# A change to a kernel

A Trainium2 kernel in raw Bass for eight cores. Each change is traced through the code before it is run; then its result is given, and at the end why.

## The inputs

From the reference program:

~~~python
kernel_name = 'mk_perceiver_d1_seqx_r2_5f099f'
~~~

The reference program's inputs, by name, type and shape, before any split over the cores:

~~~text
x: float32 [32, 64, 512]
ctx_512: float32 [32, 512, 256]
L0_xattn_Wq: float32 [512, 512]
L0_xattn_bq: float32 [512]
L0_xattn_Wk: float32 [256, 512]
L0_xattn_bk: float32 [512]
L0_xattn_Wv: float32 [256, 512]
L0_xattn_bv: float32 [512]
L0_attn_Wq: float32 [512, 512]
L0_attn_bq: float32 [512]
L0_attn_gq: float32 [512]
L0_attn_betaq: float32 [512]
L0_attn_Wk: float32 [512, 512]
L0_attn_bk: float32 [512]
L0_attn_gk: float32 [512]
L0_attn_betak: float32 [512]
L0_attn_Wv: float32 [512, 512]
L0_attn_bv: float32 [512]
L0_attn_gv: float32 [512]
L0_attn_betav: float32 [512]
L0_attn_Wfq: float32 [512, 512]
L0_attn_bfq: float32 [512]
L0_attn_Wfk: float32 [512, 512]
L0_attn_bfk: float32 [512]
L0_attn_ga: float32 [512]
L0_attn_ba: float32 [512]
L0_attn_W1: float32 [512, 2048]
L0_attn_b1: float32 [2048]
L0_attn_W2: float32 [2048, 512]
L0_attn_b2: float32 [512]
L0_ffn_gate_w: float32 [512, 8]
L0_ffn_experts: float32 [8, 512, 512]
~~~

## The kernel

This version passes the check below. Parts that the changes do not touch are left out, as marked.

~~~python
import concourse.bass as bass
from concourse import mybir
from contextlib import ExitStack
CORES = 8
B, NQ, D = 32, 64, 512
BC = B // CORES
NK, KD = 512, 256
H, DH = 16, 32
MLP = 2048
E, SLOTS = 8, 8
P = 128
TOK = BC * NQ
T = TOK // P
BPT = P // NQ
DC, CC, KC = D // P, KD // P, NK // P
HC = P // DH
KVW = P + HC
ROWB = BC * HC
LN_EPS, GATE_MIN, DEN_EPS = 1e-5, 1e-6, 1e-6
SINKHORN_ROUNDS = 8
BS = BPT * SLOTS
R = T * E
UNIT = 1024
STAGES, RING = 8, 8
LAG = 3
U_XQ, U_XK, U_XV, U_Q, U_K, U_V, U_FQ, U_FK, U_MLP = 0, 2, 3, 4, 6, 8, 10, 12, 14
MLP_UNITS = MLP // 256
# ... lines 28 to 30 left out
MLP_ORDER = _order
U_W1 = [U_MLP + MLP_ORDER.index(("w1", u)) for u in range(MLP_UNITS)]
U_W2 = [U_MLP + MLP_ORDER.index(("w2", u)) for u in range(MLP_UNITS)]
EARLY = 3
SKEW = 4
U_EXP = U_MLP + 2 * MLP_UNITS
GATHERED = 5
DENSE = E - GATHERED
U_GATHERED = U_EXP + 2 * DENSE
UNITS = U_EXP + 2 * E
ROUTED = GATHERED * BS
WHOLE = 4
PARTED = GATHERED - WHOLE
PIECES = WHOLE // PARTED
WIDTH = D // PIECES
EXPERT_ORDER = [(e, t) for t in range(T) for e in range(DENSE)]
ADD_ORDER = [EXPERT_ORDER.index((e, t)) for e in range(DENSE) for t in range(T)]
CONST_COLS = {}
# ... lines 49 to 54 left out
CONST_WIDTH = _at
LATE = CONST_COLS["off_batch"][0]
ROWS = ["gq", "betaq", "gk", "betak", "gv", "betav", "ga", "ba"]
ROWED = "qkvo"
BIASES = ["x_bv", "bq", "bk", "bv", "bfk", "b2"]
COLS = ["x_bq", "x_bk", "bfq", "bfk"]
COL_WIDTH = len(COLS) * DC + MLP // P + DC * E
QUADS = 4
POOL_UNITS = {0, 2, 3, 4, 5, 6, 8, 9, 10, 11, 12, 17, 18, 19} | {u for u in range(20, U_EXP) if u % 3 == 2}
BORROWED = (U_EXP, U_EXP + 1)
NATIVE = frozenset(U_W1[:EARLY])
LOADED = list(range(U_FQ)) + [U_FK, U_FK + 1, U_FQ, U_FQ + 1] + list(range(U_MLP, U_GATHERED))
SPLIT = [u for u in LOADED if u not in NATIVE]
RINGED = [u for u in SPLIT if u not in BORROWED]
FINISHED = list(range(U_FQ)) + [U_FQ, U_FQ + 1, U_FK, U_FK + 1] + list(range(U_MLP, U_GATHERED))
def slot_of(u):
    return RINGED.index(u) % RING
def freed_by(u):
    if u in BORROWED:
        return U_FK + 1
    n = RINGED.index(u)
    return RINGED[n - RING] if n >= RING else -1
def finished(u):
    return FINISHED.index(u) + 1
def splittable(done):
    if done < U_W1[EARLY]:
        return max(STAGES + done, STAGES + U_FK + 1)
    return max(u for u in range(U_GATHERED) if all(freed_by(v) <= done for v in SPLIT if v <= u))
def split_upto(u):
    return SPLIT[:SPLIT.index(u) + 1]
def stage_slot(n):
    return n % STAGES
def in_stage(u):
    return stage_slot(SPLIT.index(u))
def second_half(j):
    return stage_slot(len(SPLIT) + j)
def build(nc, d, out):
# ... lines 92 to 95 left out
    ALU = mybir.AluOpType
    ACT = mybir.ActivationFunctionType
    AX = mybir.AxisListType.X
    PARTS = ((0, 0), (0, 1), (1, 0))
    ctx = ExitStack()
    with ctx:
        def sb(name, shape, dt=fp32):
            return ctx.enter_context(nc.sbuf_tensor(name, shape, dt))
        def sem(name):
            return ctx.enter_context(nc.semaphore(name))
# ... lines 106 to 121 left out
        stage = sb("stage", [P, STAGES, UNIT])
        ring = sb("ring", [P, RING, 2, UNIT], f32r)
        xT = sb("xT", [P, 2, DC, TOK], f32r)
        G_SLOTS = 4
# ... lines 126 to 133 left out
        HALF = BC * NK * CC
        ctxs = area[:, 0:HALF].rearrange("p (b k c) -> p b k c", b=BC, k=KC)
        ctxT = area[:, HALF:2 * HALF].rearrange("p (c b k) -> p c b k", c=CC, b=BC)
        W = T * D
        at = [0]
        def place(width):
            at[0] += width
            return area[:, at[0] - width:at[0]]
# ... lines 142 to 148 left out
        DENSE_PRODUCTS = DENSE * T
        KEPT = DENSE_PRODUCTS - 4
# ... lines 151 to 156 left out
        pk = place(W).rearrange("p (t f) -> p t f", t=T)
# ... lines 158 to 163 left out
        s0kv = place(BC * DC * HC).rearrange("p (b c h) -> p b c h", b=BC, c=DC)
        aT = sb("aT", [P, CC * TOK])
        o32 = aT[:, :].rearrange("p (t c) -> p t c", t=T)
        aT = aT[:, :].rearrange("p (c q) -> p c q", c=CC)
        minus_half = sb("minus_half", [P, 1])
        amax = sb("amax", [P, T, 1])
        abias = sb("abias", [P, T])
        lsum = sb("lsum", [P, T])
        rl = sb("rl", [P, T])
        probe = sb("probe", [P, DC, BC])
        pm = sb("pm", [P, T, DC, DH])
        phi0 = sb("phi0", [P, DC])
        zero_key = sb("zero_key", [P, DC, HC])
        lneg = sb("lneg", [P, T, 2])
        lsm = sb("lsm", [P, T, 4])
        s0in = sb("s0in", [P, T, BPT * DC])
        den = sb("den", [P, T, DC, HC])
        gates_pad = sb("gates_pad", [P, DH])
        gates = gates_pad[:, 0:R]
        RB = BPT * DH
# ... lines 184 to 195 left out
        def native(u):
            return (g32.rearrange("p s f q -> p (s f q)"), spare, spare_T)[U_W1.index(u)]
        def half(u, w):
            if u in BORROWED:
                return (qT, kT)[u - U_EXP][:, w].rearrange("p c q -> p (c q)")
            return ring[:, slot_of(u), w, :]
        gate_of = sb("gate_of", [P, R])
        NORMS = ["x", "x1", "q", "k", "v", "o", "y"]
# ... lines 204 to 206 left out
        rstd = {n: sb("rstd_" + n, [P, T]) for n in NORMS}
        banks = ctx.enter_context(nc.psum_tensor("banks", [P, 8, 512], fp32))
        col_inv = banks[:, 1, 2 * R:3 * R]
        row_sum = banks[:, 1, 3 * R:3 * R + T]
        XT_BANKS = {"x": (2, 3), "x1": (2, 3), "o": (6, 4), "y": (6, 7)}
        XT_NTH = {"x": 0, "x1": 1, "o": 2, "y": 3}
        GATE_BANK = 0
        RAW_BANK = 1
        S0_BANKS = (5, 1)
        s0_of = [banks[:, b, 2:3] for b in S0_BANKS]
        XQ_BANKS, XK_BANKS = (0, 1, 6, 7), slice(2, 4)
        Q_BANKS, K_BANKS, V_BANKS = (0, 4), (1, 5), (6, 2)
        QT_BANKS, KT_BANKS = (7, 3), (0, 4)
        LOGIT_BANKS, FK_BANKS = QT_BANKS, K_BANKS
        FQ_BANKS = (5, 4)
        KV_PAIRS = ((0, 6), (2, 4))
        ND_PAIRS = (0, 2)
        ON_BANKS = (7, 5)
        H1_BANKS = (0, 1, 7, 5)
        EXPERT_BANKS = (4, 5, 6, 7)
        GATHER_BANKS, ROUTED_BANKS, WON_BANK = (0, 2), (3, 0), 1
        SCATTERS = [(0, 0, PIECES), (1, 0, PIECES // 2), (1, PIECES // 2, PIECES)]
        def piece(n):
            return slice(n * WIDTH, (n + 1) * WIDTH)
        def scattered(t, a, b):
            return banks[:, t * PIECES + a:t * PIECES + b, 0:WIDTH]
        def bank(k):
            return banks[:, k, :]
        def two_banks(k):
            return banks[:, k:k + 2, 0:2 * KVW].rearrange("p a (k w) -> p a k w", k=2)
        def split(ap, n):
            return ap.rearrange("p (a b) -> p a b", a=n)
        def bc(ap, n, shape):
            return ap.unsqueeze(n).broadcast_to(shape)
        def chunks(ap):
            return split(ap, 2)
        def logits_of(t):
            b = bank(LOGIT_BANKS[t])
            return b[:, 0:P], b[:, P:P + 1]
        def scores_of(t):
            b = bank(LOGIT_BANKS[t])
            return b[:, 2 * P:2 * P + H], b[:, 3 * P:3 * P + BPT * DC]
        def q_bank(f):
            return bank(XQ_BANKS[f])[:, 0:TOK]
        def tile_cols(t):
            return slice(t * P, (t + 1) * P)
# ... lines 253 to 259 left out
        first_high, hi_split = sem("first_high"), sem("hi_split")
# ... lines 261 to 266 left out
        dve_chain, pool_chain = sem("dve_chain"), sem("pool_chain")
# ... lines 268 to 279 left out
        QT_mm, QT_hi, QT_lo = sem("QT_mm"), sem("QT_hi"), sem("QT_lo")
# ... lines 281 to 283 left out
        tanh_k, pk_ready = sem("tanh_k"), sem("pk_ready")
# ... lines 285 to 293 left out
        won_zeroed, chosen_ready, won_ready, won_mm, wonT_ready = (
            sem(n) for n in ("won_zeroed", "chosen_ready", "won_ready", "won_mm", "wonT_ready"))
        gather_mm, routedT_ready, routed_mm, routed_ready, scatter_mm = (
            sem(n) for n in ("gather_mm", "routedT_ready", "routed_mm", "routed_ready", "scatter_mm"))
        def wait_low(eng, u):
            on_pool = u in POOL_UNITS
            eng.wait_ge(lo_pool if on_pool else lo_dve, len([v for v in split_upto(u) if (v in POOL_UNITS) == on_pool]))
        def wait_high(eng, u):
            if u == U_XQ:
                eng.wait_ge(first_high, 1)
            else:
                eng.wait_ge(hi_split, len(split_upto(u)) - 1)
        def wait_unit(eng, u):
            if u in NATIVE:
                eng.wait_ge(in_native, 16 * (U_W1.index(u) + 1))
            else:
                eng.wait_ge(in_unit[in_stage(u)], 16 * (SPLIT.index(u) // STAGES + 1))
        NTH = {"x_v": 1, "q": 2, "k": 3, "v": 4, "fk": 5, "w2": 6, "experts": 7}
        LAST_UNIT = {"x_v": U_XV, "q": U_Q + 1, "k": U_K + 1, "v": U_V + 1, "fk": U_FK + 1, "w2": U_EXP - 1}
        def wait_tile(eng, n, t):
            if t == 0:
                eng.wait_ge(tile0_mm, NTH[n])
            else:
                eng.wait_ge(unit_mm, finished(LAST_UNIT[n]))
        def whole(i, j):
            if i == 0:
                return rows[:, 2 * j:2 * j + 2, :] if j < WHOLE else held[:, j - WHOLE]
            return split(stage[:, second_half(j), :], 2)
        def wait_expert(eng, e, t):
            if t == 0:
                eng.wait_ge(tile0_mm, NTH["experts"] + e)
            else:
                eng.wait_ge(unit_mm, U_EXP + 2 * (e + 1))
        def low(eng, u):
            wait_high(eng, u)
            return eng.tensor_tensor(half(u, 1), stage[:, in_stage(u), :], half(u, 0).bitcast(fp32), ALU.subtract)
        block = ctx.enter_context(nc.Block())
        @block.sync
        def _(sp):
            def unit(u):
                if u in NATIVE:
                    if u == U_W1[0]:
                        sp.wait_ge(pT_mm, T)
                        sp.wait_ge(pv_mm, T)
                    sp.dma_start(native(u), d["weights"][u]).then_inc(in_native, 16)
                else:
                    n = SPLIT.index(u)
                    if n >= STAGES:
                        wait_low(sp, SPLIT[n - STAGES])
                    sp.dma_start(stage[:, in_stage(u), :], d["weights"][u]).then_inc(in_unit[in_stage(u)], 16)
            sp.dma_start(res[:, 0, :], d["x"][0]).then_inc(in_x[0], 16)
            sp.dma_start(res[:, 1, :], d["x"][1]).then_inc(in_x[1], 16)
# ... lines 346 to 352 left out
            for t in range(T):
                part = slice(t * HALF // T, (t + 1) * HALF // T)
                sp.dma_start(area[:, part], d["ctx"][:, part]).then_inc(in_ctx[t], 16)
                if t == 0:
                    sp.dma_start(cst[:, P:LATE], d["consts"][:, P:LATE]).then_inc(in_const, 16)
# ... lines 358 to 378 left out
            for n, (t, a, b) in enumerate(SCATTERS):
                part = slice(a * WIDTH, b * WIDTH)
                sp.wait_ge(x3_ready, n + 1)
                sp.dma_start(out[t][:, part], res[:, t, part]).then_inc(out_done, 16)
            sp.wait_ge(out_done, 16 * len(SCATTERS))
        @block.gpsimd
        def _(pool):
            count = [0]
            def edge(ins):
                ins.then_inc(pool_chain, 1)
                count[0] += 1
                return count[0]
            def rsqrt(n, t):
                pool.wait_ge(mv_ready[n], t + 1)
                pool.tensor_tensor(rstd[n][:, t:t + 1], mv[n][:, t, 1:2], minus_half[:, :], ALU.pow)\
                    .then_inc(rstd_ready[n], 1)
            done = [0]
            def lows(upto):
                for u in split_upto(upto)[done[0]:]:
                    if u in POOL_UNITS:
                        low(pool, u).then_inc(lo_pool, 1)
                done[0] = len(split_upto(upto))
            def quads():
                pool.wait_ge(in_const, 16)
                for q in range(QUADS):
                    pool.tensor_scalar(quad_of[:, q, :], c["ones"], c["block_mask"][:, P + q:P + q + 1], None, ALU.mult)\
                        .then_inc(quads_ready, 1)
            def add_norm(t):
                pool.wait_ge(norm_ready["x1"], t + 1)
                pool.tensor_tensor(res[:, t, :], res[:, t, :], xn[:, t, :], ALU.add).then_inc(xn_added[t], 1)
            v = edge(pool.memset(minus_half[:, :], -0.5))
            pool.memset(pm[:, :, :, :], 0.0).then_inc(zeroed, 1)
            pool.wait_ge(pool_chain, v)
            for t in range(T):
                rsqrt("x", t)
            lows(0)
            pool.wait_ge(vec_high, 1)
            pool.tensor_tensor(bk_pair[:, :, 1], col["x_bk"], bk_pair[:, :, 0].bitcast(fp32), ALU.subtract).then_inc(vec_pairs, 1)
            lows(3)
            quads()
            lows(4)
            rsqrt("x1", 0)
            lows(6)
            rsqrt("x1", 1)
            pool.wait_ge(pv_mm, T)
            pool.memset(sv[:, :, :, P:KVW], 1.0).then_inc(ones_set, 1)
            def residual(t):
                pool.wait_ge(norm_ready["o"], t + 1)
                pool.wait_ge(xn_added[t], 1)
                pool.tensor_tensor(res[:, t, :], res[:, t, :], on[:, t, :], ALU.add).then_inc(res_ready, 1)
            rsqrt("q", 0)
            lows(8)
            rsqrt("k", 0)
# ... lines 432 to 453 left out
        def _(act):
            done = [0]
            def highs(upto):
                upto = split_upto(min(upto, U_GATHERED - 1))[1:]
                for u in upto[done[0]:]:
                    wait_unit(act, u)
                    if freed_by(u) >= 0:
                        act.wait_ge(unit_mm, finished(freed_by(u)))
                    act.copy(half(u, 0), stage[:, in_stage(u), :]).then_inc(hi_split, 1)
                done[0] = max(done[0], len(upto))
            def high_halves(dst, t, bk, mm, nth, ready):
                act.wait_ge(mm, nth)
                for i in range(2):
                    act.copy(dst[:, 0, 2 * i:2 * i + 2, tile_cols(t)], split(bank(bk), DC)[:, 2 * i:2 * i + 2, :])\
                        .then_inc(ready, 1)
            def norm_high(n, t):
                high_halves(xT, t, XT_BANKS[n][t], xT_mm, XT_NTH[n] * T + t + 1, xT_hi)
            norm_high("x", 0)
            norm_high("x", 1)
            highs(1)
            act.wait_ge(in_cols, 16)
            act.copy(bk_pair[:, :, 0], col["x_bk"]).then_inc(vec_high, 1)
            highs(2)
            for u in range(2):
                act.wait_ge(unit_mm, U_XQ + u + 1)
                for o in range(2):
                    f = 2 * u + o
                    act.activation(qT[:, 0, f, :], q_bank(f), ACT.Identity,
                                   bias=col["x_bq"][:, f:f + 1]).then_inc(qT_hi, 1)
            act.activation(phi0[:, :], col["bfk"], ACT.Tanh).then_inc(tanh_0, 1)
            act.wait_ge(unit_mm, U_XK + 1)
            act.copy(aT, banks[:, XK_BANKS, 0:TOK]).then_inc(aT_ready, 1)
            def cross_probs(t):
                act.wait_ge(abias_ready, t + 1)
                act.activation(probs[:, t, :], bank(6 + t), ACT.Exp, bias=abias[:, t:t + 1],
                               accum_out=lsum[:, t:t + 1]).then_inc(probs_ready, 1)
            def probs_copy(t):
                act.wait_ge(pT_mm, t + 1)
                act.copy(pT[:, t], split(bank(2 + t), KC)).then_inc(pT_ready, 1)
            def attended_copy(t):
                act.wait_ge(pv_mm, t + 1)
                act.wait_ge(rl_ready, t + 1)
                act.activation(o32[:, t, :], bank(t)[:, 0:KD], ACT.Copy, scale=rl[:, t:t + 1]).then_inc(o_ready, 1)
            def attended_high(t):
                act.wait_ge(oT_mm, t + 1)
                act.copy(oT[:, 0, :, tile_cols(t)], split(bank(2 + t)[:, 0:CC * P], CC)).then_inc(oT_hi, 1)
            highs(3)
            cross_probs(0)
# ... lines 502 to 519 left out
            def queries_high(t):
                high_halves(qT, t, QT_BANKS[t], QT_mm, t + 1, QT_hi)
            def keys_high(t):
                high_halves(kT, t, KT_BANKS[t], KT_mm, t + 1, KT_hi)
            def probe_exp(t):
                act.wait_ge(lm_ready, t + 1)
                lw, s0_exp = logits_of(t)
                act.activation(lw, lw, ACT.Exp, bias=lneg[:, t, 1:2], accum_out=lsm[:, t, 0:1])
                act.activation(s0_exp, lneg[:, t, 1:2], ACT.Exp).then_inc(exp_ready, 1)
            def key_features(t):
                wait_tile(act, "fk", t)
                act.activation(pk[:, t, :], bank(FK_BANKS[t]), ACT.Tanh).then_inc(tanh_k, 1)
            def query_features(u):
                act.wait_ge(unit_mm, finished(U_FQ + u))
                halves = chunks(bank(FQ_BANKS[u]))
                for o in range(2):
                    f = 2 * u + o
                    ins = act.activation(halves[:, o, :], halves[:, o, :], ACT.Tanh, bias=col["bfq"][:, f:f + 1])
                ins.then_inc(tanh_q, 1)
                act.wait_ge(tanh_q, u + 1)
                act.activation(pqT[:, 2 * u:2 * u + 2, :], halves, ACT.Identity, bias=1.0).then_inc(pq_ready, 1)
            def second_blocks(t):
                act.wait_ge(kv_mm, t + 1)
                for h in range(HC):
                    act.activation(kv[:, t * BPT + 1, :, h * DH:(h + 1) * DH].rearrange("p (a k) w -> p a k w", a=2),
                                   two_banks(KV_PAIRS[t][1])[:, :, :, h * DH:(h + 1) * DH], ACT.Copy,
                                   scale=c["block_mask"][:, P + h:P + h + 1]).then_inc(kv_block, 1)
            def attended_T(t):
                act.wait_ge(xn_added[t], 1)
                act.wait_ge(xT_mm, XT_NTH["o"] * T + t + 1)
                for i in range(2):
                    act.copy(raw_T[:, t, 2 * i:2 * i + 2], split(bank(XT_BANKS["o"][t]), DC)[:, 2 * i:2 * i + 2]).then_inc(a32_ready, 1)
            queries_high(0)
            highs(12)
# ... lines 554 to 585 left out
            def raw_copy(t):
                act.wait_ge(raw_mm, t + 1)
                act.copy(raw_T[:, t], split(bank(RAW_BANK), DC)).then_inc(raw_ready, 1)
# ... lines 589 to 593 left out
            def keep(n):
                e, t = EXPERT_ORDER[n]
                wait_expert(act, e, t)
                act.copy(kept[:, n, :], bank(EXPERT_BANKS[n % len(EXPERT_BANKS)])).then_inc(kept_ready, 1)
# ... lines 598 to 608 left out
        def _(dve):
            count = [0]
            def edge(ins):
                ins.then_inc(dve_chain, 1)
                count[0] += 1
                return count[0]
            def after(v):
                dve.wait_ge(dve_chain, v)
            done = [0]
            def lows(upto):
                upto = split_upto(min(upto, U_GATHERED - 1))
                for u in upto[done[0]:]:
                    if u not in POOL_UNITS:
                        low(dve, u).then_inc(lo_dve, 1)
                done[0] = max(done[0], len(upto))
            def stats(n, t, ap):
                after(edge(dve.bn_stats(bn[n][:, t, 0:6], ap)))
                dve.bn_aggr(mv[n][:, t, :], bn[n][:, t, :]).then_inc(mv_ready[n], 1)
            def norm(n, t, out_, in_):
                dve.wait_ge(rstd_ready[n], t + 1)
                dve.tensor_scalar(out_, in_, mv[n][:, t, 0:1], rstd[n][:, t:t + 1], ALU.subtract, ALU.mult)\
                    .then_inc(norm_ready[n], 1)
            def like(vector, ap):
                return split(vector, DC) if len(ap.shape) == 3 else vector
            def centre(n, t, out_, in_, gain):
                dve.wait_ge(in_rows[n], 16)
                dve.wait_ge(mv_ready[n], t + 1)
                return edge(dve.scalar_tensor_tensor(out_, in_, mv[n][:, t, 0:1], like(row[gain], in_), ALU.subtract, ALU.mult))
            def scale(n, t, out_, in_, shift, centred):
                after(centred)
                dve.wait_ge(rstd_ready[n], t + 1)
                dve.scalar_tensor_tensor(out_, in_, rstd[n][:, t:t + 1], like(row[shift], in_), ALU.mult, ALU.add)\
                    .then_inc(norm_ready[n], 1)
            def low_halves(dst, t, bk, hi, nth, ready):
                dve.wait_ge(hi, 2 * nth + 2)
                for i in range(2):
                    dve.tensor_tensor(dst[:, 1, 2 * i:2 * i + 2, tile_cols(t)], split(bank(bk), DC)[:, 2 * i:2 * i + 2, :],
                                      dst[:, 0, 2 * i:2 * i + 2, tile_cols(t)].bitcast(fp32), ALU.subtract)\
                        .then_inc(ready, 1)
            def norm_low(n, t):
                low_halves(xT, t, XT_BANKS[n][t], xT_hi, XT_NTH[n] * T + t, xT_lo)
            dve.memset(idle[:, :], 0.0).then_inc(idle_ready, 1)
            dve.memset(gates_pad[:, :], 0.0)
            dve.memset(bn_all[:, :, :, 6:8], 0.0)
            after(edge(dve.memset(bn_all[:, :, :, 8:9], D * LN_EPS)))
            for t in range(T):
                dve.wait_ge(in_x[t], 16)
                stats("x", t, res[:, t, :])
            for t in range(T):
                norm("x", t, xn[:, t, :], res[:, t, :])
            wait_unit(dve, U_XQ)
            dve.tensor_copy(half(U_XQ, 0), stage[:, in_stage(U_XQ), :]).then_inc(first_high, 1)
            norm_low("x", 0)
            norm_low("x", 1)
            lows(2)
            for f in range(DC):
                dve.wait_ge(qT_hi, f + 1)
                dve.scalar_tensor_tensor(qT[:, 1, f, :], q_bank(f),
                                         col["x_bq"][:, f:f + 1], qT[:, 0, f, :].bitcast(fp32),
                                         ALU.add, ALU.subtract).then_inc(qT_lo, 1)
            for t in range(T):
                if t == 0:
                    dve.wait_ge(s0_mm, 1)
                    dve.tensor_reduce(s0_of[0], bank(S0_BANKS[0])[:, 0:2], AX, ALU.add).then_inc(s0_ready, 1)
                dve.wait_ge(sc_mm, t + 1)
                max_done = edge(dve.tensor_reduce(amax[:, t, 0:1], bank(6 + t), AX, ALU.max))
                if t == 1:
                    dve.wait_ge(s0_mm, 2)
                    dve.tensor_reduce(s0_of[1], bank(S0_BANKS[1])[:, 0:2], AX, ALU.add).then_inc(s0_ready, 1)
                after(max_done)
                dve.wait_ge(s0_ready, t + 1)
                dve.scalar_tensor_tensor(abias[:, t:t + 1], amax[:, t, 0:1], s0_of[t], s0_of[t],
                                         ALU.add, ALU.subtract, reverse1=True).then_inc(abias_ready, 1)
            for t in range(T):
                dve.wait_ge(probs_ready, t + 1)
# ... lines 684 to 690 left out
            def attended_low(t):
                dve.wait_ge(oT_hi, t + 1)
                dve.tensor_tensor(oT[:, 1, :, tile_cols(t)], split(bank(2 + t)[:, 0:CC * P], CC),
                                  oT[:, 0, :, tile_cols(t)].bitcast(fp32), ALU.subtract).then_inc(oT_lo, 1)
            for i in range(2):
                dve.wait_ge(bias_high, i + 1)
                part = slice(i * D, (i + 1) * D)
                dve.scalar_tensor_tensor(bias[:, part], bias_raw[:, part], c["bias_low"], bias[:, part].bitcast(fp32),
                                         ALU.mult, ALU.add).then_inc(bias_ready, 1)
                if i == 0:
                    attended_low(0)
# ... lines 702 to 704 left out
            attended_low(1)
            dve.wait_ge(norm_ready["x1"], 1)
            dve.tensor_tensor(res[:, 0, :], bank(4), xn[:, 0, :], ALU.add).then_inc(xn_added[0], 1)
            norm_low("x1", 0)
            wait_tile(dve, "x_v", 1)
            dve.tensor_tensor(res[:, 1, :], bank(5), res[:, 1, :], ALU.add).then_inc(x1_ready, 1)
            dve.wait_ge(x1_ready, 1)
            stats("x1", 1, res[:, 1, :])
            norm("x1", 1, xn[:, 1, :], res[:, 1, :])
            lows(7)
            PROJ_BANKS = {"q": Q_BANKS, "k": K_BANKS, "v": V_BANKS}
            def project(n, t):
                wait_tile(dve, n, t)
                stats(n, t, bank(PROJ_BANKS[n][t]))
            def queries(t):
                b = bank(Q_BANKS[t])
                scale("q", t, qn[:, t, :], b, "betaq", centre("q", t, b, b, "gq"))
            def keys(t):
                b = bank(K_BANKS[t])
                scale("k", t, kn[:, t, :], b, "betak", centre("k", t, b, b, "gk"))
            def values(t):
                b = split(bank(V_BANKS[t]), DC)
                scale("v", t, sv[:, t, :, 0:P], b, "betav", centre("v", t, b, b, "gv"))
            def queries_low(t):
                low_halves(qT, t, QT_BANKS[t], QT_hi, t, QT_lo)
            def keys_low(t):
                low_halves(kT, t, KT_BANKS[t], KT_hi, t, KT_lo)
            def probes(t):
                pairs = slice(t * BPT, (t + 1) * BPT)
                dve.wait_ge(QT_mm, t + 1)
                v = edge(dve.tensor_reduce(probe[:, :, pairs], bank(QT_BANKS[t]).rearrange("p (c b q) -> p c b q", c=DC, b=BPT),
                                           AX, ALU.add))
                dve.wait_ge(zeroed, 1)
                after(v)
                dve.tensor_tensor(pm[:, t, :, t * BPT * HC:(t + 1) * BPT * HC].rearrange("p c (b h) -> p c b h", b=BPT),
                                  bc(probe[:, :, pairs], 3, [P, DC, BPT, HC]),
                                  c["probe_mask"].unsqueeze(1).unsqueeze(1).broadcast_to([P, DC, BPT, HC]), ALU.mult)\
                    .then_inc(pm_ready, 1)
            def probe_max(t):
                lw, _ = logits_of(t)
                dve.wait_ge(in_late, 16)
                dve.wait_ge(lg_mm, t + 1)
                after(edge(dve.tensor_tensor(lw, lw, c["off_batch"][:, tile_cols(t)], ALU.add)))
                after(edge(dve.tensor_reduce(lneg[:, t, 0:1], lw, AX, ALU.max)))
                dve.tensor_scalar(lneg[:, t, 1:2], lneg[:, t, 0:1], 0.0, -1.0, ALU.max, ALU.mult).then_inc(lm_ready, 1)
            def probe_scores(t):
                lw, s0_exp = logits_of(t)
                dve.wait_ge(exp_ready, t + 1)
                after(edge(dve.tensor_tensor(lsm[:, t, 2:3], lsm[:, t, 0:1], s0_exp, ALU.add)))
                after(edge(dve.reciprocal(lsm[:, t, 3:4], lsm[:, t, 2:3])))
                dve.tensor_scalar(lm[:, tile_cols(t)], lw, lsm[:, t, 3:4], None, ALU.mult)
                mine = slice(t * BPT * DC, (t + 1) * BPT * DC)
                dve.scalar_tensor_tensor(s0in[:, t, :], s0_exp.broadcast_to([P, BPT * DC]), lsm[:, t, 3:4],
                                         c["row_is_bc"][:, mine], ALU.mult, ALU.mult).then_inc(score_ready, 1)
            def weighted_keys(t):
                score, by_batch = scores_of(t)
                dve.wait_ge(ex_mm, t + 1)
                after(zk_done)
                s0_done = edge(dve.tensor_tensor(
                    s0kv[:, t * BPT:(t + 1) * BPT], bc(by_batch.rearrange("p (b c) -> p b c", b=BPT), 3, [P, BPT, DC, HC]),
                    zero_key[:, :, :].unsqueeze(1).broadcast_to([P, BPT, DC, HC]), ALU.mult))
                dve.wait_ge(tanh_k, t + 1)
                by_head = pk[:, t, :].rearrange("p (h e) -> p h e", h=H)
                dve.scalar_tensor_tensor(by_head, by_head, 1.0, bc(score, 2, [P, H, DH]), ALU.add, ALU.mult).then_inc(pk_ready, 1)
                return s0_done
            def blocks(t, s0_done):
                dve.wait_ge(kv_mm, t + 1)
                after(s0_done)
                for bt in range(BPT):
                    first = 0 if bt == 0 else P
                    if bt == 1:
                        dve.wait_ge(kv_block, HC * (t + 1))
                    found = two_banks(KV_PAIRS[t][bt])
                    sums = found[:, :, :, P:KVW]
                    after(edge(dve.tensor_tensor(sums, sums, s0kv[:, t * BPT + bt].rearrange("p (a k) h -> p a k h", a=2), ALU.add)))
                    dve.tensor_tensor(
                        kv[:, t * BPT + bt, :, first:KVW].rearrange("p (a k) w -> p a k w", a=2), found[:, :, :, first:KVW],
                        c["block_mask"][:, first:KVW].unsqueeze(1).unsqueeze(1).broadcast_to([P, 2, 2, KVW - first]), ALU.mult)\
                        .then_inc(kv_ready, 1)
            def products(t):
                return two_banks(ND_PAIRS[t])
            def inverses(t):
                dve.wait_ge(nd_mm, t + 1)
                after(edge(dve.tensor_scalar(den[:, t, :, :].rearrange("p (a k) h -> p a k h", a=2),
                                             products(t)[:, :, :, P:KVW], DEN_EPS, None, ALU.add)))
                return edge(dve.reciprocal(den[:, t, :, :], den[:, t, :, :]))
            def attended(t):
                after(inverses(t))
                for a in range(2):
                    v = edge(dve.tensor_tensor(
                        bank(ON_BANKS[t])[:, a * 256:(a + 1) * 256].rearrange("p (k h e) -> p k h e", k=2, h=HC),
                        products(t)[:, a, :, 0:P].rearrange("p k (h e) -> p k h e", h=HC),
                        bc(den[:, t, 2 * a:2 * a + 2, :], 3, [P, 2, HC, DH]), ALU.mult))
                after(v)
                stats("o", t, bank(ON_BANKS[t]))
            def attended_centre(t):
                return centre("o", t, bank(ON_BANKS[t]), bank(ON_BANKS[t]), "ga")
            def attended_scale(t, centred):
                scale("o", t, on[:, t, :], bank(ON_BANKS[t]), "ba", centred)
# ... lines 804 to 847 left out
            def x2(t):
                wait_tile(dve, "w2", t)
                dve.wait_ge(res_ready, t + 1)
                dve.tensor_tensor(res[:, t, :], bank(2 + t), res[:, t, :], ALU.add).then_inc(x2_ready, 1)
                dve.wait_ge(x2_ready, t + 1)
                stats("y", t, res[:, t, :])
            def y_norm(t):
                norm("y", t, y[:, t, :], res[:, t, :])
            def gate_mean(t):
                dve.wait_ge(rstd_ready["y"], t + 1)
                dve.tensor_scalar(mean_part[:, t, :], gate_sum[:, :], mv["y"][:, t, 0:1], rstd["y"][:, t:t + 1], ALU.mult, ALU.mult)\
                    .then_inc(mean_ready, 1)
            def gate_values(t):
                dve.wait_ge(mean_ready, t + 1)
                dve.wait_ge(gl_mm, t + 1)
                return edge(dve.scalar_tensor_tensor(gates[:, t * E:(t + 1) * E], bank(GATE_BANK)[:, t * E:(t + 1) * E],
                                                     rstd["y"][:, t:t + 1], mean_part[:, t, :], ALU.mult, ALU.subtract))
# ... lines 865 to 938 left out
        def _(pe):
            ident = c["ident"]
            def keep_clock(n, bk=7):
                for _ in range(n):
                    pe.matmul(bank(bk), idle[:, 0:P], idle[:, :], start=True, stop=True)
            def transposes(bk, in_, n):
                for k in range(n):
                    ins = pe.transpose(bank(bk)[:, k * P:(k + 1) * P], in_(k), ident)
                return ins
            BY_OUTPUT = [(o, part, k) for o in range(2) for part in PARTS for k in range(DC)]
            BY_PART = [(o, part, k) for part in PARTS for o in range(2) for k in range(DC)]
            BY_INPUT = [(o, part, 2 * i + k) for i in range(2) for o in range(2) for part in PARTS for k in range(2)]
            def chunks_of(bk):
                return [bank(bk)[:, o * TOK:(o + 1) * TOK] for o in range(2)]
# ... lines 953 to 967 left out
            def add_bias(out_, n, first=True):
                i = BIASES.index(n)
                at, q = i // QUADS * D, i % QUADS
                pe.wait_ge(bias_ready, i // QUADS + 1)
                pe.wait_ge(quads_ready, q + 1)
                pe.matmul(out_, quad_of[:, q, :], bias[:, at:at + D], start=first, stop=False)
            def moving(u, out_, x, first=False, last=True, between=lambda k: None, ready=lambda l: None):
                wait_high(pe, u)
                for n, (w, l) in enumerate(PARTS):
                    if w == 0:
                        ready(l)
                    else:
                        wait_low(pe, u)
                    for k in range(2):
                        ins = pe.matmul(out_, x(l, k), half(u, w)[:, k * D:(k + 1) * D],
                                        start=(first and k == 0 and n == 0), stop=(last and k == 1 and n == len(PARTS) - 1))
                        between(2 * n + k)
                return ins
            def projection(u, t, bks, xT_, bias_=None, ready=lambda l, i: None, between=lambda: None, within=lambda k: None):
                if bias_ is not None:
                    add_bias(bank(bks[t]), bias_)
                for i in range(2):
                    ins = moving(u + i, bank(bks[t]), lambda l, k: xT_[:, l, 2 * i + k, tile_cols(t)], last=(i == 1),
                                 ready=lambda l: ready(l, i), between=lambda k: within(6 * i + k))
                    if t == T - 1:
                        ins.then_inc(unit_mm, 1)
                    if i == 0:
                        between()
                if t == 0:
                    ins.then_inc(tile0_mm, 1)
            def norm_transposes(n, t, bk, src, mm):
                pe.wait_ge(norm_ready[n], t + 1)
                transposes(bk, lambda k: src[:, t, k * P:(k + 1) * P], DC).then_inc(mm, 1)
            def x_transposes(n, t, src):
                norm_transposes(n, t, XT_BANKS[n][t], src, xT_mm)
            def half_ready(n, t, i, l=1):
                pe.wait_ge(xT_lo if l == 1 else xT_hi, 2 * (XT_NTH[n] * T + t) + i + 1)
            def both_ready(n):
                def ready(l, k):
                    if k % 2 == 0:
                        half_ready(n, T - 1, k // 2, l)
                return ready
            pe.wait_ge(idle_ready, 1)
            def load_up(n, bk=7):
                for _ in range(n):
                    pe.matmul(bank(bk), res[:, 0, 0:P], res[:, 0, :], start=True, stop=True)
# ... lines 1014 to 1021 left out
            for u in range(2):
                stationary(U_XQ + u, [q_bank(2 * u + o) for o in range(2)], xT, both_ready("x") if u == 0 else lambda l, k: None,
                           BY_PART if u == 0 else BY_OUTPUT)
            def by_key_bias(t):
                for k in range(DC):
                    for l in range(2):
                        ins = pe.matmul(bank(S0_BANKS[t])[:, 0:2], qT[:, l, k, tile_cols(t)], bk_pair[:, k, :],
                                        start=(k == 0 and l == 0), stop=(k == DC - 1 and l == 1))
                ins.then_inc(s0_mm, 1)
            stationary(U_XK, [banks[:, XK_BANKS][:, o, 0:TOK] for o in range(2)], qT, lambda l, k: pe.wait_ge((qT_hi, qT_lo)[l], k + 1), BY_INPUT)
            pe.wait_ge(vec_pairs, 1)
            by_key_bias(0)
            pe.wait_ge(in_ctxT, 16)
            pe.wait_ge(aT_ready, 1)
            for t in range(T):
                for k in range(CC):
                    for bt in range(BPT):
                        b = t * BPT + bt
                        ins = pe.matmul(bank(6 + t)[bt * NQ:(bt + 1) * NQ, :], aT[:, k, b * NQ:(b + 1) * NQ], ctxT[:, k, b, :],
                                        start=(k == 0), stop=(k == CC - 1))
                ins.then_inc(sc_mm, 1)
            by_key_bias(1)
            def probs_transposes(t):
                pe.wait_ge(probs_ready, t + 1)
                transposes(2 + t, lambda k: probs[:, t, k * P:(k + 1) * P], KC).then_inc(pT_mm, 1)
            def probs_context(t, chunks=range(KC)):
                pe.wait_ge(in_ctx[t], 16)
                pe.wait_ge(pT_ready, t + 1)
                for k in chunks:
                    for bt in range(BPT):
                        ins = pe.matmul(bank(t)[bt * NQ:(bt + 1) * NQ, 0:KD], pT[:, t, k, bt * NQ:(bt + 1) * NQ],
                                        ctxs[:, t * BPT + bt, k, :], start=(k == 0), stop=(k == KC - 1))
                if k == KC - 1:
                    ins.then_inc(pv_mm, 1)
            def attended_transposes(t):
                pe.wait_ge(o_ready, t + 1)
                transposes(2 + t, lambda k: o32[:, t, k * P:(k + 1) * P], CC).then_inc(oT_mm, 1)
            def attended_values(t):
                moving(U_XV, bank(4 + t), lambda l, k: oT[:, l, k, tile_cols(t)],
                       ready=lambda l: pe.wait_ge((oT_hi, oT_lo)[l], t + 1))\
                    .then_inc(unit_mm if t == T - 1 else tile0_mm, 1)
            probs_transposes(0)
            probs_context(0)
            probs_transposes(1)
            add_bias(bank(4), "x_bv", first=False)
            attended_transposes(0)
            add_bias(bank(5), "x_bv")
            probs_context(1, range(KC // 2))
            attended_values(0)
            probs_context(1, range(KC // 2, KC))
            add_bias(bank(Q_BANKS[0]), "bq")
            attended_transposes(1)
# ... lines 1074 to 1079 left out
            def query_transposes(t):
                norm_transposes("q", t, QT_BANKS[t], qn, QT_mm)
            def key_transposes(t):
                norm_transposes("k", t, KT_BANKS[t], kn, KT_mm)
            def probe_logits(t):
                pe.wait_ge(pm_ready, t + 1)
                pe.wait_ge(KT_lo, 2 * (t + 1))
                lw, _ = logits_of(t)
                for l in range(2):
                    for k in range(DC):
                        ins = pe.matmul(lw[k * DH:(k + 1) * DH, :], pm[:, t, k, :], kT[:, l, k, tile_cols(t)].bitcast(fp32),
                                        start=(l == 0), stop=(l == 1))
                ins.then_inc(lg_mm, 1)
            def token_scores(t):
                pe.wait_ge(score_ready, t + 1)
                score, by_batch = scores_of(t)
                pe.matmul(score, lm[:, tile_cols(t)], c["head_of_row"], start=True, stop=True)
                pe.matmul(by_batch, c["row_to_feature"], s0in[:, t, :], start=True, stop=True).then_inc(ex_mm, 1)
            def key_features(t, within=lambda k: None):
                if t == 1:
                    pe.wait_ge(pq_ready, 1)
                projection(U_FK, t, FK_BANKS, kT, "bfk", ready=lambda l, i: pe.wait_ge((KT_hi, KT_lo)[l], 2 * t + i + 1),
                           within=within)
            def query_features(u):
                if u == 1:
                    pe.wait_ge(KT_lo, 2 * T)
                stationary(U_FQ + u, chunks_of(FQ_BANKS[u]), qT, lambda l, k: pe.wait_ge((QT_hi, QT_lo)[l], 2 + k // 2 + 1))
            def keys_by_values(t):
                pe.wait_ge(ones_set, 1)
                pe.wait_ge(norm_ready["v"], t + 1)
                pe.wait_ge(pk_ready, t + 1)
                if t == 1:
                    pe.wait_ge(pq_ready, 2)
                for k in range(DC):
                    for bt in range(BPT):
                        ins = pe.matmul(bank(KV_PAIRS[t][bt] + k // 2)[:, (k % 2) * KVW:(k % 2 + 1) * KVW],
                                        pk[bt * NQ:(bt + 1) * NQ, t, k * P:(k + 1) * P], sv[bt * NQ:(bt + 1) * NQ, t, k, :],
                                        start=True, stop=True)
                ins.then_inc(kv_mm, 1)
            def by_queries(t, u):
                pe.wait_ge(pq_ready, u + 1)
                pe.wait_ge(kv_ready, BPT * (t + 1))
                pe.wait_ge(kv_block, HC * (t + 1))
                for k in range(2 * u, 2 * u + 2):
                    for bt in range(BPT):
                        b = t * BPT + bt
                        ins = pe.matmul(bank(ND_PAIRS[t] + k // 2)[bt * NQ:(bt + 1) * NQ, (k % 2) * KVW:(k % 2 + 1) * KVW],
                                        pqT[:, k, b * NQ:(b + 1) * NQ], kv[:, b, k, :], start=True, stop=True)
                if u == 1:
                    ins.then_inc(nd_mm, 1)
            def early_up(u, t):
                wait_unit(pe, U_W1[u])
                for o in range(2):
                    for k in range(DC):
                        if o == 0 and k % 2 == 0:
                            pe.wait_ge(a32_ready, 2 * t + k // 2 + 1)
                        at = k * 256 + o * P
                        ins = pe.matmul(bank(H1_BANKS[u])[:, o * TOK + t * P:o * TOK + (t + 1) * P],
                                        native(U_W1[u])[:, at:at + P], raw_T[:, t, k, :],
                                        start=(k == 0), stop=(k == DC - 1))
                if t == T - 1:
                    ins.then_inc(unit_mm, 1)
# ... lines 1142 to 1152 left out
            key_transposes(1)
            projection(U_V, 1, V_BANKS, xT)
            token_scores(0)
            query_features(0)
            keys_by_values(0)
            probe_logits(1)
            query_features(1)
            by_queries(0, 0)
            token_scores(1)
            key_features(1, within=lambda k: by_queries(0, 1) if k == 2 else None)
            keep_clock(4, 6)
            keys_by_values(1)
            x_transposes("o", 0, on)
            early_up(0, 0)
            for u in range(2):
                by_queries(1, u)
            for u in range(1, EARLY):
                early_up(u, 0)
            pe.wait_ge(mv_ready["o"], T)
# ... lines 1172 to 1174 left out
            for u in range(EARLY):
                early_up(u, 1)
            def down(u, t, between=lambda k: None):
                last = u == MLP_UNITS - 1
                ins = moving(U_W2[u], bank(2 + t), lambda l, k: gT[:, u % G_SLOTS, l, k, tile_cols(t)], last=last, between=between)
                if t == T - 1:
                    ins.then_inc(unit_mm, 1)
                elif last:
                    ins.then_inc(tile0_mm, 1)
# ... lines 1184 to 1193 left out
            def raw_transposes(t):
                pe.wait_ge(x2_ready, t + 1)
                transposes(RAW_BANK, lambda k: res[:, t, k * P:(k + 1) * P], DC).then_inc(raw_mm, 1)
            def gate_logits(t):
                pe.wait_ge(raw_ready, t + 1)
                for k in range(DC):
                    ins = pe.matmul(bank(GATE_BANK)[:, t * E:(t + 1) * E], raw_T[:, t, k, :], gw[:, k, :],
                                    start=(k == 0), stop=(k == DC - 1))
                ins.then_inc(gl_mm, 1)
# ... lines 1203 to 1214 left out
            FIRST_ROUND, PER_ROUND = 11, 6
            LAST_ROUND = FIRST_ROUND + PER_ROUND * (SINKHORN_ROUNDS - 1)
# ... lines 1217 to 1239 left out
            def dense(n, i):
                e, t = EXPERT_ORDER[n]
                if i == 0 and n >= len(EXPERT_BANKS):
                    pe.wait_ge(kept_ready, n - len(EXPERT_BANKS) + 1)
                ins = moving(U_EXP + 2 * e + i, bank(EXPERT_BANKS[n % len(EXPERT_BANKS)]),
                             lambda l, k: xT[:, l, 2 * i + k, tile_cols(t)],
                             first=(i == 0), last=(i == 1), between=lambda k: routing(12 * n + 6 * i + k),
                             ready=lambda l: half_ready("y", t, i, l))
                if t == T - 1:
                    ins.then_inc(unit_mm, 1)
                elif i == 1:
                    ins.then_inc(tile0_mm, 1)
# ... lines 1252 to 1263 left out
            S = T * BS
            def slots_of(j, k):
                return routedT[:, k, j * S:(j + 1) * S]
# ... lines 1267 to 1287 left out
            def from_whole(t, pieces):
                for n in pieces:
                    pe.matmul(scattered(t, n, n + 1)[:, 0, :], wonT[:, 0, t, :], routed[0][:, piece(n)], start=True, stop=False)
            def from_parted(t, pieces):
                for n in pieces:
                    mine = slice(n * P // PIECES, (n + 1) * P // PIECES)
                    ins = pe.matmul(scattered(t, n, n + 1)[:, 0, :], wonT[mine, 1, t, :], routed[1][mine, :], start=False, stop=True)
                ins.then_inc(scatter_mm, 1)
# ... lines 1296 to 1306 left out
    def put(name, value):
        a, b = CONST_COLS[name]
        cc[:, a:b] = value
    heads = p[:, None] // DH == np.arange(HC)[None, :]
# ... lines 1311 to 1326 left out
def kernel(**inputs):
# ... lines 1328 to 1332 left out
    def stationary(w):
        return [w[:, j:j + 256].reshape(4, P, 256).transpose(1, 0, 2).reshape(P, UNIT) for j in range(0, w.shape[1], 256)]
    def moving(w):
        return [w[j:j + 256].reshape(2, P, 512).transpose(1, 0, 2).reshape(P, UNIT) for j in range(0, w.shape[0], 256)]
# ... lines 1337 to 1345 left out
    def by_feature(v):
        return v.reshape(-1, P).T
    def vector(n):
        return a["L0_xattn_" + n[2:]] if n.startswith("x_") else a["L0_attn_" + n]
# ... lines 1350 to 1358 left out
    for core in range(CORES):
# ... lines 1360 to 1366 left out
    d = {n[3:]: nc.dram_tensor(n, v.shape, _mybir.dt.from_np(v.dtype), kind="ExternalInput").ap()
         for n, v in maps[0].items()}
    out = nc.dram_tensor("out", (T, P, D), _mybir.dt.float32, kind="ExternalOutput").ap()
# ... lines 1370 to 1373 left out
~~~

## The check

Each version is built for the chip and then run in the instruction-level simulator with its race detector on. The run must end, and the outputs must be finite and agree with the reference within bounds. A version can fail by a data race, a semaphore race, a deadlock, NaN or inf, wrong values, a read of memory that it has not written, or a refusal by the build. The simulator fills memory that was never written with NaN and refuses most reads of bytes that still belong to an earlier tile.

## Change 1, to the kernel above

~~~diff
--- before.py
+++ after.py
@@ -170,7 +170,7 @@
         abias = sb("abias", [P, T])
         lsum = sb("lsum", [P, T])
         rl = sb("rl", [P, T])
-        probe = sb("probe", [P, DC, BC])
+        PROBE_BANKS = (3, 1)
         pm = sb("pm", [P, T, DC, DH])
         phi0 = sb("phi0", [P, DC])
         zero_key = sb("zero_key", [P, DC, HC])
@@ -300,7 +300,7 @@
             eng.wait_ge(lo_pool if on_pool else lo_dve, len([v for v in split_upto(u) if (v in POOL_UNITS) == on_pool]))
         def wait_high(eng, u):
             if u == U_XQ:
-                eng.wait_ge(first_high, 1)
+                eng.wait_ge(first_high, 2)
             else:
                 eng.wait_ge(hi_split, len(split_upto(u)) - 1)
         def wait_unit(eng, u):
@@ -416,10 +416,10 @@
             pool.tensor_tensor(bk_pair[:, :, 1], col["x_bk"], bk_pair[:, :, 0].bitcast(fp32), ALU.subtract).then_inc(vec_pairs, 1)
             lows(3)
             quads()
-            lows(4)
             rsqrt("x1", 0)
+            lows(5)
+            rsqrt("x1", 1)
             lows(6)
-            rsqrt("x1", 1)
             pool.wait_ge(pv_mm, T)
             pool.memset(sv[:, :, :, P:KVW], 1.0).then_inc(ones_set, 1)
             def residual(t):
@@ -470,6 +470,8 @@
                 high_halves(xT, t, XT_BANKS[n][t], xT_mm, XT_NTH[n] * T + t + 1, xT_hi)
             norm_high("x", 0)
             norm_high("x", 1)
+            wait_unit(act, U_XQ)
+            act.copy(half(U_XQ, 0)[:, UNIT // 2:UNIT], stage[:, in_stage(U_XQ), UNIT // 2:UNIT]).then_inc(first_high, 1)
             highs(1)
             act.wait_ge(in_cols, 16)
             act.copy(bk_pair[:, :, 0], col["x_bk"]).then_inc(vec_high, 1)
@@ -528,7 +530,9 @@
                 act.activation(s0_exp, lneg[:, t, 1:2], ACT.Exp).then_inc(exp_ready, 1)
             def key_features(t):
                 wait_tile(act, "fk", t)
-                act.activation(pk[:, t, :], bank(FK_BANKS[t]), ACT.Tanh).then_inc(tanh_k, 1)
+                for i in range(2):
+                    part = slice(i * D // 2, (i + 1) * D // 2)
+                    act.activation(pk[:, t, part], bank(FK_BANKS[t])[:, part], ACT.Tanh).then_inc(tanh_k, 1)
             def query_features(u):
                 act.wait_ge(unit_mm, finished(U_FQ + u))
                 halves = chunks(bank(FQ_BANKS[u]))
@@ -657,7 +661,7 @@
             for t in range(T):
                 norm("x", t, xn[:, t, :], res[:, t, :])
             wait_unit(dve, U_XQ)
-            dve.tensor_copy(half(U_XQ, 0), stage[:, in_stage(U_XQ), :]).then_inc(first_high, 1)
+            dve.tensor_copy(half(U_XQ, 0)[:, 0:UNIT // 2], stage[:, in_stage(U_XQ), 0:UNIT // 2]).then_inc(first_high, 1)
             norm_low("x", 0)
             norm_low("x", 1)
             lows(2)
@@ -730,14 +734,14 @@
             def keys_low(t):
                 low_halves(kT, t, KT_BANKS[t], KT_hi, t, KT_lo)
             def probes(t):
-                pairs = slice(t * BPT, (t + 1) * BPT)
+                probe = bank(PROBE_BANKS[t])[:, 0:DC * BPT].rearrange("p (c b) -> p c b", c=DC)
                 dve.wait_ge(QT_mm, t + 1)
-                v = edge(dve.tensor_reduce(probe[:, :, pairs], bank(QT_BANKS[t]).rearrange("p (c b q) -> p c b q", c=DC, b=BPT),
+                v = edge(dve.tensor_reduce(probe, bank(QT_BANKS[t]).rearrange("p (c b q) -> p c b q", c=DC, b=BPT),
                                            AX, ALU.add))
                 dve.wait_ge(zeroed, 1)
                 after(v)
                 dve.tensor_tensor(pm[:, t, :, t * BPT * HC:(t + 1) * BPT * HC].rearrange("p c (b h) -> p c b h", b=BPT),
-                                  bc(probe[:, :, pairs], 3, [P, DC, BPT, HC]),
+                                  bc(probe, 3, [P, DC, BPT, HC]),
                                   c["probe_mask"].unsqueeze(1).unsqueeze(1).broadcast_to([P, DC, BPT, HC]), ALU.mult)\
                     .then_inc(pm_ready, 1)
             def probe_max(t):
@@ -763,9 +767,12 @@
                 s0_done = edge(dve.tensor_tensor(
                     s0kv[:, t * BPT:(t + 1) * BPT], bc(by_batch.rearrange("p (b c) -> p b c", b=BPT), 3, [P, BPT, DC, HC]),
                     zero_key[:, :, :].unsqueeze(1).broadcast_to([P, BPT, DC, HC]), ALU.mult))
-                dve.wait_ge(tanh_k, t + 1)
-                by_head = pk[:, t, :].rearrange("p (h e) -> p h e", h=H)
-                dve.scalar_tensor_tensor(by_head, by_head, 1.0, bc(score, 2, [P, H, DH]), ALU.add, ALU.mult).then_inc(pk_ready, 1)
+                for i in range(2):
+                    heads = slice(i * H // 2, (i + 1) * H // 2)
+                    dve.wait_ge(tanh_k, 2 * t + i + 1)
+                    by_head = pk[:, t, :].rearrange("p (h e) -> p h e", h=H)[:, heads]
+                    dve.scalar_tensor_tensor(by_head, by_head, 1.0, bc(score[:, heads], 2, [P, H // 2, DH]), ALU.add, ALU.mult)\
+                        .then_inc(pk_ready, 1)
                 return s0_done
             def blocks(t, s0_done):
                 dve.wait_ge(kv_mm, t + 1)
@@ -1040,7 +1047,6 @@
                         ins = pe.matmul(bank(6 + t)[bt * NQ:(bt + 1) * NQ, :], aT[:, k, b * NQ:(b + 1) * NQ], ctxT[:, k, b, :],
                                         start=(k == 0), stop=(k == CC - 1))
                 ins.then_inc(sc_mm, 1)
-            by_key_bias(1)
             def probs_transposes(t):
                 pe.wait_ge(probs_ready, t + 1)
                 transposes(2 + t, lambda k: probs[:, t, k * P:(k + 1) * P], KC).then_inc(pT_mm, 1)
@@ -1061,6 +1067,7 @@
                        ready=lambda l: pe.wait_ge((oT_hi, oT_lo)[l], t + 1))\
                     .then_inc(unit_mm if t == T - 1 else tile0_mm, 1)
             probs_transposes(0)
+            by_key_bias(1)
             probs_context(0)
             probs_transposes(1)
             add_bias(bank(4), "x_bv", first=False)
@@ -1107,10 +1114,11 @@
             def keys_by_values(t):
                 pe.wait_ge(ones_set, 1)
                 pe.wait_ge(norm_ready["v"], t + 1)
-                pe.wait_ge(pk_ready, t + 1)
                 if t == 1:
                     pe.wait_ge(pq_ready, 2)
                 for k in range(DC):
+                    if k % 2 == 0:
+                        pe.wait_ge(pk_ready, 2 * t + k // 2 + 1)
                     for bt in range(BPT):
                         ins = pe.matmul(bank(KV_PAIRS[t][bt] + k // 2)[:, (k % 2) * KVW:(k % 2 + 1) * KVW],
                                         pk[bt * NQ:(bt + 1) * NQ, t, k * P:(k + 1) * P], sv[bt * NQ:(bt + 1) * NQ, t, k, :],
@@ -1159,7 +1167,7 @@
             query_features(1)
             by_queries(0, 0)
             token_scores(1)
-            key_features(1, within=lambda k: by_queries(0, 1) if k == 2 else None)
+            key_features(1, within=lambda k: by_queries(0, 1) if k == 1 else None)
             keep_clock(4, 6)
             keys_by_values(1)
             x_transposes("o", 0, on)
~~~

### Trace

1. The hunks in order.
- `probe` leaves SBUF; `PROBE_BANKS = (3, 1)` names PSUM banks.
- `wait_high` for `U_XQ` now needs `first_high` 2.
- Pool: `lows(4)` goes, `lows(5)` is placed between the two x1 rsqrts, and `lows(6)` follows.
- ACT copies columns 512:1024 of unit 0 into ring slot 0 and increments `first_high`.
- ACT `key_features` becomes two tanh halves, with `tanh_k` twice per tile.
- DVE copies only columns 0:512 of unit 0.
- `probes(t)` writes and reads 8 fp32 columns of bank 3 or bank 1.
- `weighted_keys` becomes two halves, with `pk_ready` twice per tile.
- PE: `by_key_bias(1)` moves behind `probs_transposes(0)`; the `pk_ready` wait moves inside the k loop; `by_queries(0, 1)` is placed after matmul index 1 instead of 2.

2. Unit 0 conversion. The stage slot is 0, and both copiers call `wait_unit(…, U_XQ)`, so `in_unit[0]` must reach 16. The halves 0:512 and 512:1024 cover 1024 columns without overlap. Each copier adds 1 to `first_high`, and every waiter asks for 2, the total; neither order matters. Could the stage be reloaded under ACT's read? SPLIT[8] goes through `wait_low(sp, SPLIT[0])`, which needs `lo_pool` 1. Pool's `low(pool, 0)` first calls `wait_high`, which needs both copies. The reload and its increment to 32 therefore follow both waits and both reads.

3. Could ACT's new wait deadlock? It sits behind `norm_high("x", 1)`, which needs `xT_mm` 2. That needs the x norms, which use Pool's `rsqrt("x", t)`, issued before `lows(0)`. Nothing in those norms needs `first_high`. DVE does its half before `norm_low`, so there is no cycle. The operands are an SBUF source and an SBUF f32r destination, as in `highs`.

4. Pool order. `rsqrt("x1", 0)` needs `mv_ready["x1"]` 1, hence `attended_values(0)` on unit 3. `wait_low` for 3 counts units 0, 2 and 3 on Pool, all given by `lows(3)`; `quads()` also precedes. The low of unit 4 gates the load of SPLIT[12], which is unit 10, far beyond the cross-attention units.

5. Does `rsqrt("x1", 1)` now wait on something that needs unit 6? Its statistics wait for `wait_tile(dve, "x_v", 1)`, i.e. `unit_mm` 4. The PE lines after `attended_transposes(1)` are left out. A key projection placed before the second attended values would also need unit 7. That low is made by DVE in `lows(7)`, after `stats("x1", 1, …)`, so such an order would already deadlock in the passing kernel. Units 4 and 5 come from `lows(5)`, so a query projection in that place is served.

6. `by_key_bias(1)`. PE first waits for `probs_ready` 1. That needs `abias_ready` 1, which needs `s0_mm` 1 and `sc_mm` 1, both issued earlier. DVE's t=1 trip takes `sc_mm` 2, then `s0_mm` 2, which comes after `probs_transposes(0)`. No cycle arises.

7. Is bank 1 still safe there? It held q_bank(1), whose ACT and DVE readers are covered by the `qT_hi` and `qT_lo` waits of the `U_XK` product. The next PE writer is `probs_context(1)`, behind `pT_ready` 2, `probs_ready` 2 and `abias_ready` 2. The last of these follows the DVE read of `s0_of[1]`. qT is rewritten only after `QT_mm`, later on PE, and matmuls complete in order.

8. Tanh halves. Tile 0 gives `tanh_k` 1, 2 and tile 1 gives 3, 4; DVE asks for `2 * t + i + 1`, the same values. Head slices 0:8 and 8:16 times 32 give columns 0:256 and 256:512, matching `part`. `score[:, heads]` broadcasts to [128, 8, 32]. ACT may work on the second half of pk while DVE edits the first; the bytes are disjoint. ACT reads bank 1 (or 5) while DVE reads the score in bank 7 (or 3), so the banks differ.

9. PE starts earlier on pk. Tile 0: k=0 waits for 1 and k=2 for 2; tile 1: 3 and 4. k=0,1 read columns 0:256. At tile 0 they write banks 0 and 6, while bank 1 (FK) and bank 7 (scores) may still be read. Banks 1 and 7 are written at k=2,3, after `pk_ready` 2. At tile 1 banks 2 and 4 are written first, and 3 and 5 after `pk_ready` 4. Bank 4's tanh reader is covered by `pq_ready` 2 and bank 2 by `norm_ready["v"]` 2. The split of banks matches the split of readers exactly. No other printed line waits on `pk_ready` or `tanh_k`.

10. `by_queries(0, 1)` after index 1: index 2 produces no semaphore that the waits on `pq_ready` 2, `kv_ready` 2 or `kv_block` 4 could need. `query_features(1)` and `keys_by_values(0)` precede on PE. It writes bank 1, while the open FK accumulation is in bank 5, so its `start=True` cannot clear that group's bits (the Trainium skill, PSUM page: zero region is one bank).

11. The probe operands. The reduce reads QT bank 7 or 3 and writes fp32 to PSUM, which is legal. The product has one PSUM tensor input and one SBUF mask, within the one-PSUM-input rule. `after(v)` orders write before read. The reduce yields [128, 4, 2], fitting `DC * BPT` = 8 columns.

12. Who else uses bank 3 around `probes(0)`? Earlier it held x1 tile 1's transposes; later it holds `QT_BANKS[1]`. `query_transposes(1)` waits for `norm_ready["q"]` 2, from DVE's `queries(1)`. If `probes(0)` precedes `queries(1)` on DVE, the chain closes; otherwise PE could write bank 3 concurrently. The DVE call order is in lines left out.

13. Bank 1 around `probes(1)`: before it, K tile 0, whose last accessor before the transposes is DVE's own `keys(0)`. After it comes FK tile 0, whose `add_bias` waits only for bias and quads. `key_features(0)` is called in left-out PE lines before `key_transposes(1)`. A preceding PE wait on later DVE work would be needed, for instance the `pm_ready` and `KT_lo` waits of `probe_logits(0)`. The printed lines neither supply nor deny it.

14. Weighing. All count changes balance, and the moved PE and Pool work has no printed cycle. The riskiest new access is the probe in banks 3 and 1. Its inner order is closed by `after(v)`, but its order against PE rests on unseen call order. No printed line shows a conflict, and both banks have a plausible idle window between their old and new tenants. The forecast is a pass; a PSUM race at the probe would be the first failure otherwise.

Verdict before the run: it passes the check (chance of passing: 66 in 100).

### Result

The version failed with a data race.

~~~text
PsumBankConflict: PSUM bank conflict (core 0): PE WRITE(banks) and the earlier DVE WRITE(banks) both use PSUM bank 1, partitions 0-31, and nothing orders them: the earlier instruction is DVE instruction #90 and engine PE is only synchronized with DVE instructions through #89.
Prior Instruction I-679 : DVE TensorReduce wait:S[QT_mm]>=2 out=[dt.float32@banks_set+512:[[4096, 128], [1, 8]]] in=[dt.float32@banks_set+1536:[[4096, 128], [64, 8], [1, 64]]] op=AluOpType.add axis=AxisListType.X  update:S[dve_chain]++1
Current Instruction I-1441 :  PE Matmult wait:S[pk_ready]>=2 out=[dt.float32@banks_set+512:[[4096, 128], [1, 132]]] in=[dt.float32@area_set+3400:[[8192, 64], [1, 132]], dt.float32@area_set+5472:[[8192, 64], [1, 128]]] start_tensor_calc=True stop_tensor_calc=True tile_size=(64, 128) tile_position=(0, 0) 
~~~

## Trying a fix

DVE instruction #90, the tensor_reduce behind QT_mm 2, is the reduce of probes(1): PROBE_BANKS[1] puts its 8 columns in bank 1. The current PE instruction, behind pk_ready 2, is the k=2 matmul of keys_by_values(0): bank KV_PAIRS[0][0] + 1 = 1, 132 columns. PE is synchronized only through DVE #89, likely the second pk half, so neither the reduce nor the product that reads it back is ordered; the matmul may overwrite the probe. The change's PROBE_BANKS line sets this off; step 9 counted only the tanh and score readers. PE must wait for that product, hence pm_ready 2. The wait belongs before k=2, the first write of bank 1 there; probe_logits(1) asks for it only afterwards. Another bank would meet other tenants. Bank 3 got past query_transposes(1) in this run.

~~~diff
--- before.py
+++ after.py
@@ -1120,4 +1120,6 @@
                     if k % 2 == 0:
                         pe.wait_ge(pk_ready, 2 * t + k // 2 + 1)
+                    if t == 0 and k == 2:
+                        pe.wait_ge(pm_ready, T)
                     for bt in range(BPT):
                         ins = pe.matmul(bank(KV_PAIRS[t][bt] + k // 2)[:, (k % 2) * KVW:(k % 2 + 1) * KVW],
~~~

pm_ready 2 comes from the last reader of the probe, so PE's bank 1 write follows both DVE accesses. Deadlock is unlikely: #90 directly follows #89, which PE has already waited for, and its QT_mm 2 is behind the QT_hi waits of query_features(0), earlier on PE. The total of pm_ready is T. What remains is a second fault hidden later, in the tile 1 halves or the moved by_queries; their printed counts balance. Chance of passing: 86 in 100.

The patched version passed the check.

The pass confirms the order: the wait for `pm_ready` 2 puts both DVE accesses before the bank 1 write. The fault is cured; the patched version was not run on a chip. The k = 2 and 3 matmuls give up any overlap with `probes(1)`, while the probe stays in PSUM. Keeping tile 1's probe in SBUF would also serve, at the cost of that part of the change. That #89 is the second pk half remains likely, since the DVE call order is left out.

## Why change 1 failed

The PSUM page of the Trainium skill gives the rule: two engines on one bank and quadrant need an order, whichever columns they touch. Before the change the tile 1 reduce wrote SBUF `probe` and touched PSUM only as a reader of bank 3, so it had no part in bank 1. On a chip an actual overlap would raise `PSUM_COLLISION` and could drop the DVE write; whether it overlaps depends on timing.

The trace in hindsight. Step 13 failed. It took FK tile 0's `add_bias` as the next PE user of bank 1 and looked for protection in `probe_logits(0)`. That order of tenants is false: PE was synchronized through #89 and was waiting for `pk_ready` 2, so the reduce follows `weighted_keys(0)`, which itself waits for the tanh of FK tile 0. FK tile 0 is the tenant before the probe. "The printed lines neither supply nor deny it" speaks of a wait before `key_features(0)` and looks past the printed PE sequence, where the next tenant stands ahead of the wait for `pm_ready` 2. To be safe without a new wait, a DVE count that PE had already waited for, directly or through another engine's count, had to follow `probes(1)`, which no printed line gives.

Step 9 had the time of the bank 1 write right, but "The split of banks matches the split of readers exactly" left out the new probe user. Step 14's "No printed line shows a conflict" and "plausible idle window" rest on the same omission. Step 12's bank 3 placement survives in the patched version.

To carry over. When scratch moves from SBUF into a PSUM bank, list every access by another engine to that bank, before and after the scratch is in use, and check that each is ordered against the scratch's accesses. For a later PE write, a wait at or before it must cover the scratch's last DVE access; a wait that PE reaches after the write does not protect it.
